# A change to a kernel

A Trainium2 kernel in raw Bass. Each change is traced through the code before it is run; then its result is given, and at the end why.

## The inputs

From the reference program:

~~~python
kernel_name = 'mk_sandwich_d1_jaxref_r4_68f5f3'
_drawn_inputs = setup_inputs
def setup_inputs(seed: int=0):
    np.random.seed(seed)
    _w = jnp.asarray
    def _L0_attn_setup():
        import jax, jax.numpy as jnp
        import numpy as np
        import math
        B, S, E, H = (4, 512, 256, 16)
        HD = E // H
        key = jax.random.key(seed)
        k1, k2, k3 = jax.random.split(key, 3)
        Q = jax.random.normal(k1, (B, S, E), dtype=jnp.float32)
        W_packed = jax.random.normal(k2, (E, 3 * E), dtype=jnp.float32) * (1.0 / math.sqrt(E))
        b_packed = jnp.zeros((3 * E,), dtype=jnp.float32)
        W_out = jax.random.normal(k3, (E, E), dtype=jnp.float32) * (1.0 / math.sqrt(E))
        b_out = jnp.zeros((E,), dtype=jnp.float32)
        return {'Q': Q, 'W_packed': W_packed, 'b_packed': b_packed, 'W_out': W_out, 'b_out': b_out}
    _L0_attn_in = _L0_attn_setup()
    def _L0_ffn_setup():
        import jax, jax.numpy as jnp
        import numpy as np
        B, M, D = (4, 512, 256)
        N, P = (64, 32)
        key = jax.random.key(seed)
        k1, k2, k3, k4 = jax.random.split(key, 4)
        x = jax.random.normal(k1, (B, M, D), dtype=jnp.float32)
        phi = jax.random.normal(k2, (D, N, P), dtype=jnp.float32) * (1.0 / np.sqrt(D))
        W = jax.random.normal(k3, (N, D, D), dtype=jnp.float32) * (1.0 / np.sqrt(D))
        b = jax.random.normal(k4, (N, D), dtype=jnp.float32) * 0.01
        return {'x': x, 'phi': phi, 'W': W, 'b': b}
    _L0_ffn_in = _L0_ffn_setup()
    _d = {'L0_attn_Q': _L0_attn_in['Q'], 'L0_attn_W_packed': _L0_attn_in['W_packed'], 'L0_attn_b_packed': _L0_attn_in['b_packed'], 'L0_attn_W_out': _L0_attn_in['W_out'], 'L0_attn_b_out': _L0_attn_in['b_out'], 'L0_ffn_phi': _L0_ffn_in['phi'], 'L0_ffn_W': _L0_ffn_in['W'], 'L0_ffn_b': _L0_ffn_in['b']}
    _x0 = _d['L0_attn_Q']
    _d['L0_attn_Q'] = jax.random.normal(jax.random.fold_in(jax.random.key(seed), 1), (8, 1024, 256), dtype=_x0.dtype)
    del _x0
    return _d
def setup_inputs(seed=0):
    import zlib
    import numpy as np
    out = dict(_drawn_inputs(seed))
    spreads = {'L0_attn_b_packed': (0.0, 0.1), 'L0_attn_b_out': (0.0, 0.1)}
    factors = {}
    for name, (base, spread) in spreads.items():
        noise = np.random.default_rng([zlib.crc32(name.encode()), seed]).standard_normal(out[name].shape)
        drawn = base * np.exp(spread * noise) if base else spread * noise
        out[name] = jnp.asarray(drawn.astype(out[name].dtype))
    for name, factor in factors.items():
        out[name] = (out[name] * factor).astype(out[name].dtype)
    return out
~~~

## The kernel

This version passes the check below. Parts that the changes do not touch are left out, as marked.

~~~python
from contextlib import ExitStack
import concourse.bass as bass
from concourse import mybir
F32 = mybir.dt.float32
BF16 = mybir.dt.bfloat16
F32R = mybir.dt.float32r
ACT = mybir.ActivationFunctionType
ALU = mybir.AluOpType
AX = mybir.AxisListType
P = 128
HALF = 512
EPS = 1e-5
NEG = -3.0e38
HEADS, HD, QUAD = 16, 16, 4
# ... lines 15 to 20 left out
ONE = 1
# ... lines 22 to 28 left out
    def sb(self, name, shape, dt=F32):
        return self.stack.enter_context(self.nc.sbuf_tensor(f"{self.prefix}_{name}", shape, dt))
    def ps(self, name, shape, dt=F32):
        return self.stack.enter_context(self.nc.psum_tensor(f"{self.prefix}_{name}", shape, dt))
    def sem(self, name):
        s = self.stack.enter_context(self.nc.semaphore(f"{self.prefix}_{name}"))
        self.all_sems.append(s)
        return s
# ... lines 37 to 44 left out
class Steps:
    def __init__(self, eng, sem, base, per_body=None):
        self.eng, self.sem, self.base, self.n, self.per_body = eng, sem, base, 0, per_body
# ... lines 48 to 51 left out
    def wait(self):
        self.eng.wait_ge(self.sem, ONE + self.base + self.n)
    def end(self):
        assert self.per_body == self.n, (self.per_body, self.n)
def flat(ap):
    return ap.rearrange("p a b -> p (a b)")
def load_constants(nc, place, ident, identb, mask):
    made = place.sem("made")
    place.start_sems()
    with nc.Block() as block:
        @block.gpsimd
        def _(pool):
            pool.memset(ident[:, :], 0.0).then_inc(made, 1)
            pool.memset(mask[:, :], 0.0).then_inc(made, 1)
# ... lines 66 to 71 left out
            pool.tensor_copy(identb[:, :], ident[:, :]).then_inc(made, 1)
            pool.wait_ge(made, ONE + 5)
class Moments:
# ... lines 75 to 80 left out
    def of(self, dve, step, rows, columns):
        st = self.stats
        for i, t in enumerate(rows):
            step.done(dve.bn_stats(st[:, i, :], t))
        step.wait()
        step.done(dve.tensor_tensor(self.mean2[:, :], st[:, :, 1], st[:, :, 4], ALU.add))
        step.done(dve.tensor_tensor(self.diff[:, :], st[:, :, 1], st[:, :, 4], ALU.subtract))
        step.done(dve.tensor_tensor(self.dev[:, :], st[:, :, 2], st[:, :, 5], ALU.add))
        step.wait()
        step.done(dve.scalar_tensor_tensor(out=self.square[:, :], in0=self.diff[:, :], scalar=columns / 4, in1=self.diff[:, :],
                                           op0=ALU.mult, op1=ALU.mult))
        step.done(dve.tensor_scalar(self.mean[:, :], self.mean2[:, :], 0.5 * self.sign, None, ALU.mult))
        step.wait()
        step.done(dve.tensor_tensor(self.dev[:, :], self.dev[:, :], self.square[:, :], ALU.add))
# ... lines 95 to 105 stand in the diff
    return not isinstance(u, int) or u >= n
def is_unit(u, units):
    return not isinstance(u, int) or 0 <= u < units
def project_qkv(nc, x, w_packed, b_packed, ident, parts_out, v_out):
    B, S, E = x.shape
    HALVES, NT, ET = S // HALF, HALF // P, E // P
# ... lines 112 to 114 left out
    with Place(nc, "qkv") as place:
        sb, ps, sem, sems = place.sb, place.ps, place.sem, place.sems
# ... lines 117 to 122 left out
        xnT = [sb(f"xnT{k}", [P, ET, HALF]) for k in range(2)]
        moments = [Moments(place, f"x{k}", NT) for k in range(2)]
        rstd = [sb(f"rstd{k}", [P, NT]) for k in range(2)]
        qk = [sb(f"qk{c}", [P, HALF]) for c in range(QKT)]
        rest = [sb(f"rest{c}", [P, HALF]) for c in range(QKT)]
        parts = [[sb(f"parts{k}{c}", [P, 3, HALF], BF16) for c in range(QKT)] for k in range(2)]
        v_ones = [sb(f"v_ones{k}", [P, NT, HEADS, 2 * HD]) for k in range(2)]
        turned = [ps(f"turned{t}", [P, HALF]) for t in range(ET)]
# ... lines 131 to 146 left out
        with nc.Block() as block:
# ... lines 148 to 162 left out
                def body(u, j, i):
                    k = j % 2
                    if is_unit(u + AHEAD, UNITS):
                        if at_least(u, 1):
                            sp.wait_ge(xn_ready, ONE + u)
                        load(i, j + AHEAD)
                    columns = u * HALF if isinstance(u, int) else sp.snap(u * HALF)
                    for c in range(QKT):
                        sp.wait_ge(part2_ready, ONE + QKT * u + c + 1)
                        sp.dma_start(parts_out[:, c * P:(c + 1) * P, bass.ds(columns, HALF)].rearrange("i p n -> p i n"),
                                     parts[k][c][:, :, :]).then_inc(parts_stored[k], 16)
                    sp.wait_ge(v_ready, ONE + 2 * u + 2)
                    sp.dma_start(v_out[bass.ds(i * (NBUF // HALVES) + j // HALVES, 1), :, j % HALVES * NT:(j % HALVES + 1) * NT, :]
                                 .rearrange("o p t n -> (o p) t n"),
                                 v_ones[k][:, :, :, :].rearrange("p t h d -> p t (h d)")).then_inc(v_stored[k], 16)
# ... lines 178 to 182 left out
            def _(pool):
# ... lines 184 to 192 left out
                def body(u, j, i):
                    k = j % 2
                    for c in range(QKT):
                        if c == 1 and (is_unit(u + 2, UNITS)):
                            root(u + 2, k)
                        pool.wait_ge(part1_ready, ONE + QKT * u + c + 1)
                        pool.tensor_tensor(parts[k][c][:, 2, :], rest[c][:, :], parts[k][c][:, 1, :], ALU.subtract).then_inc(part2_ready, 1)
                rounds(pool, body, UNITS, NBUF)
            @block.vector
            def _(dve):
# ... lines 203 to 223 left out
                def body(u, j, i):
# ... lines 225 to 227 left out
                    for c in range(QKT):
# ... lines 229 to 231 left out
                        dve.tensor_tensor(rest[c][:, :], qk[c][:, :], parts[k][c][:, 0, :], ALU.subtract).then_inc(rest_ready, 1)
# ... lines 233 to 258 left out
                def body(u, j, i):
                    k = j % 2
                    for c in range(QKT):
                        act.wait_ge(qk_ps_ready, ONE + QKT * u + c + 1)
                        if at_least(u, 1):
                            act.wait_ge(rest_ready, ONE + QKT * u - QKT + c + 1)
                        act.activation(qk[c][:, :], qk_ps[c][:, :], ACT.Identity, bias=b_qk[:, c:c + 1]).then_inc(qk_ready, 1)
                        if c == 0 and at_least(u, 2):
                            act.wait_ge(parts_stored[k], ONE + 16 * QKT * stored_before(i, j))
                        act.wait_ge(qk_ready, ONE + QKT * u + c + 1)
                        act.activation(parts[k][c][:, 0, :], qk[c][:, :], ACT.Copy).then_inc(part0_ready, 1)
                    if is_unit(u + 1, UNITS):
                        turned_away(u + 1, (j + 1) % 2)
# ... lines 272 to 284 left out
                def body(u, j, i):
                    k = j % 2
                    pe.wait_ge(xnT_ready, ONE + u + 1)
                    for c in range(QKT):
                        if at_least(u, 1):
                            pe.wait_ge(qk_ready, ONE + QKT * u - QKT + c + 1)
                        for e in range(ET):
                            ins = pe.matmul(qk_ps[c][:, :], w[:, e, c * P:(c + 1) * P], xnT[k][:, e, :],
                                            start=(e == 0), stop=(e == ET - 1))
                        ins.then_inc(qk_ps_ready, 1)
                    if is_unit(u + 1, UNITS):
                        turn(u + 1, (j + 1) % 2)
                    for t in range(NT):
                        if t % 2 == 0 and at_least(u, 1):
                            pe.wait_ge(v_ready, ONE + 2 * u - 2 + t // 2 + 1)
                        for e in range(ET):
                            ins = pe.matmul(v_ps[t // 2][:, t % 2, :], xnT[k][:, e, t * P:(t + 1) * P], w[:, e, 2 * E:3 * E],
                                            start=(e == 0), stop=(e == ET - 1))
                        if t % 2:
                            ins.then_inc(v_ps_ready, 1)
                rounds(pe, body, UNITS, NBUF)
def attend(nc, parts_in, v_in, identb, mask, out_T, inverse_out):
    B, _, KT, _ = v_in.shape
    S = KT * P
    HPAD = 2 * HD
    VW = QUAD * HPAD
    with Place(nc, "att") as place:
        sb, ps, sem, sems = place.sb, place.ps, place.sem, place.sems
# ... lines 313 to 319 stand in the diff
        o_sb = sb("o_sb", [P, 2, HALF])
        den, inverse = sb("den", [P, P]), sb("inverse", [P, P])
        QT = S // P
        mx = sb("mx", [P, QUAD, QT])
# ... lines 324 to 327 left out
        row_ps = [ps(f"row_ps{i}", [P, 2, HALF]) for i in range(2)]
        NCOL = 3
        col_ps = [ps(f"col_ps{i}", [P, HALF]) for i in range(NCOL)]
        o_ps = ps("o_ps", [P, HALF])
# ... lines 332 to 334 left out
        ones_ready, ones_copied, gate_open = sem("ones_ready"), sem("ones_copied"), sem("gate_open")
        row_ready, row_used = sems("row_ready", 2), sems("row_used", 2)
# ... lines 337 to 355 left out
        def wait_exp(eng, q, k):
            n = k * QUAD + QUAD - 1
            eng.wait_ge(col_used[n % NCOL], ONE + COLS * q + n // NCOL + 1)
# ... lines 359 to 364 left out
        def paced_rows():
            marks, at = [], 0
# ... lines 367 to 384 left out
        def chunks_of(g):
            qt, heads = groups[g]
# ... lines 387 to 390 left out
        def use(q, gi):
            return RING * q + gi // 2
# ... lines 393 to 404 left out
        with nc.Block() as block:
            @block.sync
            def _(sp):
                def load(q, g, b, used=True):
# ... lines 409 to 411 left out
                    for rows, parts, base in ((q_rows[g], Q_PART, 0), (k_rows[g], K_PART, HEADS * HD)):
                        for i, part in enumerate(parts):
                            src = parts_in[part, base + g * QUAD * HD:base + (g + 1) * QUAD * HD, tokens]
                            sp.dma_start(rows[i * HD:(i + 1) * HD, :, :],
                                         src.rearrange("(h r) n -> r h n", r=HD)).then_inc(loaded[g], 16)
# ... lines 417 to 419 left out
                def load_shift(q, g):
                    sp.wait_ge(row_used[0], ONE + turn_use(q) + 1)
                    sp.dma_start(q_rows[g][SCORE_ROWS:SCORE_ROWS + SHIFT_ROWS, :, :],
                                 shift_T[:, :]).then_inc(shift_loaded[g], 16)
                def store(q, g, b):
                    sp.wait_ge(o_out, ONE + 2 * q + 2)
                    sp.dma_start(out_T.rearrange("b r n -> (b r) n")[bass.ds(q * P, P), :], flat(o_sb[:, :, :])
# ... lines 427 to 433 left out
                def store_inverse(b):
                    sp.wait_ge(inverse_made, ONE + b + 1)
                    sp.dma_start(inverse_out[b].rearrange("h (c n) -> (h c) n", n=P), inverse[:, :]).then_inc(inverse_stored, 16)
                def body(b, g, two, three):
                    q = b * NQUAD + g
                    if b > 0 and g == 1:
                        load_den(b - 1)
                    if b > 0 and g == 3:
                        store_inverse(b - 1)
                    if three:
                        load(q + 3, (g + 3) % NQUAD, b + (g + 3) // NQUAD)
                    if not (b == B - 1 and g == NQUAD - 1):
                        load_shift(q + 1, (g + 1) % NQUAD)
                    store(q, g, b)
                quad_loop(sp, body)
                load_den(B - 1)
                store_inverse(B - 1)
# ... lines 451 to 457 stand in the diff
                    q = b * NQUAD + g
                    for k in range(NB):
                        _, first, width, diagonal = block_columns(k)
                        i = k % NPROB
                        if diagonal:
                            pool.wait_ge(gate_open, ONE + 1 + GATES * q + gates_before(k))
                            wait_exp(pool, q, k)
                            pool.tensor_tensor(gate[:, 1:2], gate[:, 0:1], gate[:, 0:1], ALU.add).then_inc(gate_open, 1)
                            pool.affine_select(out=probs[i][:, :, 0:P], in_=probs[i][:, :, 0:P], compare_op=ALU.is_ge, fill=0.0,
                                               base=0, pattern=[[0, QUAD], [1, P]], channel_multiplier=-1).then_inc(probs_masked[i], 1)
                quad_loop(pool, body)
            @block.scalar
            def _(act):
                def exponentials(q, k):
                    _, first, width, diagonal = block_columns(k)
                    i = k % NPROB
                    act.wait_ge(probs_used[i], ONE + BLKS * q + k // NPROB)
                    for h in range(QUAD):
# ... lines 476 to 478 left out
                        ins = act.activation(probs[i][:, h, 0:width], col_ps[slot][:, 0:width], ACT.Exp, scale=float(HD) ** -0.5)
                        ins.then_inc(col_used[slot], 1)
                def evacuate(q, n):
                    k = (KT, NB)[n] - 1
# ... lines 483 to 489 stand in the diff
                    exponentials(0, k)
                def body(b, g, two, three):
                    q = b * NQUAD + g
                    for (ahead, k), kv in ORDER:
                        if not ahead or two or g == NQUAD - 2:
                            exponentials(q + ahead, k)
                        if kv == KT - 1:
                            evacuate(q, 0)
                    evacuate(q, 1)
                quad_loop(act, body)
            @block.vector
            def _(dve):
                def reduce_group(q, gi, before):
                    qt, heads = groups[gi]
# ... lines 504 to 514 stand in the diff
                def turn_shift(before):
                    g, b = before
                    dve.wait_ge(shift_loaded[g], ONE + 16 * b)
                    return dve.tensor_copy(shift_T[:, :], row_ps[0][TURNED].bitcast(BF16))
                def invert(b):
# ... lines 520 to 522 left out
                    dve.reciprocal(inverse[:, :], den[:, :]).then_inc(inverse_made, 1)
                def split_maxima(q):
                    dve.wait_ge(row_used[0], ONE + use(q, NG - 2) + 1)
                    dve.wait_ge(row_used[1], ONE + use(q, NG - 1) + 1)
                    step = Steps(dve, dve_step, q * DVE_QUAD, DVE_QUAD)
                    mxf = flat(mx[:, :, :])
                    step.done(dve.tensor_scalar(shift[:, 0, :], mxf, -1.0, None, ALU.mult))
                    step.done(dve.tensor_scalar(neg[:, :], mxf, -1.0, None, ALU.mult))
                    step.wait()
                    step.done(dve.tensor_tensor(neg_rest[:, :], neg[:, :], shift[:, 0, :], ALU.subtract))
                    step.wait()
                    step.done(dve.tensor_copy(shift[:, 1, :], neg_rest[:, :]))
                    step.wait()
# ... lines 536 to 541 stand in the diff
                for gi in range(NG):
                    reduce_group(1, gi, (0, 0))
                split_maxima(1)
                def body(b, g, two, three):
                    q = b * NQUAD + g
                    before = (g, b + 1)
                    if b > 0 and g == 2:
                        invert(b - 1)
                    if two:
                        for gi in range(NG):
                            reduce_group(q + 2, gi, before)
                        split_maxima(q + 2)
                    elif g == NQUAD - 2:
                        dve.wait_ge(row_ready[0], ONE + turn_use(q + 1) + 1)
                        turn_shift(before).then_inc(row_used[0], 1)
# ... lines 557 to 559 left out
            def _(pe):
                def row_chunk(q, g, n):
                    gi, part = n // 2, n % 2
                    qt, heads = groups[gi]
                    slot = gi % 2
                    h, bank, k0, width, last = chunks_of(gi)[part]
# ... lines 566 to 577 stand in the diff
                        ins.then_inc(row_ready[slot], 1)
                def turn(q):
                    pe.wait_ge(shift_ready, ONE + q + 1)
                    return pe.transpose(row_ps[0][TURNED].bitcast(BF16), shift[:, :, :].rearrange("p a b -> p (a b)"), identb[:, :])
# ... lines 582 to 584 left out
                def scores(q, g, k, h):
                    q0, _, width, _ = block_columns(k)
# ... lines 587 to 589 left out
                    pe.matmul(col_ps[slot][:, 0:width], k_rows[g][0:SCORE_ROWS + SHIFT_ROWS, h, kt * P:(kt + 1) * P],
                              q_rows[g][0:SCORE_ROWS + SHIFT_ROWS, h, q0:q0 + width], start=True, stop=True
                              ).then_inc(col_ready[slot], 1)
                def pv(q, g, b, k):
                    c, kt = blocks[k]
                    _, first, width, diagonal = block_columns(k)
# ... lines 596 to 600 left out
                    if diagonal:
# ... lines 602 to 605 left out
                    for h in range(QUAD):
                        ins = pe.matmul(o_ps[h * HPAD:(h + 1) * HPAD, first:HALF], v_ones[g][:, kt, h * HPAD:(h + 1) * HPAD],
                                        probs[i][:, h, 0:width], start=(kt == 0), stop=last, skip_group_check=True)
                    ins.then_inc(probs_used[i], 1)
                def body(b, g, two, three):
                    q = b * NQUAD + g
                    g2, b2 = (g + 2) % NQUAD, b + (g + 2) // NQUAD
                    if two:
                        pe.wait_ge(loaded[g2], ONE + 16 * 12 * (b2 + 1))
                    done = 0
                    for n, ((ahead, k), kv) in enumerate(ORDER):
                        if not two and g == NQUAD - 2 and n == 0:
                            pe.wait_ge(row_used[0], ONE + turn_use(q + 1))
                            turn(q + 1).then_inc(row_ready[0], 1)
                        for h in range(QUAD):
                            if not ahead:
                                scores(q, g, k, h)
                            elif two or g == NQUAD - 2:
                                if k == 0 and h == 0:
                                    pe.wait_ge(shift_loaded[(g + 1) % NQUAD], ONE + 16 * (b + (g + 1) // NQUAD + 1))
                                scores(q + 1, (g + 1) % NQUAD, k, h)
                            if two:
                                rows_until(q + 2, g2, done, PACE[n * QUAD + h])
                                done = PACE[n * QUAD + h]
# ... lines 630 to 636 stand in the diff
                pe.wait_ge(shift_loaded[0], ONE + 16)
                pe.wait_ge(ones_copied, ONE + NQUAD - 1)
                for k in range(PV_LAG):
# ... lines 640 to 642 left out
def close_attention(nc, x, att_T, w_out, b_out, ident, inverse_in, x1_out, res, phi):
    B, S, E = x.shape
    HALVES, NT, ET = S // HALF, HALF // P, E // P
# ... lines 646 to 649 left out
    with Place(nc, "close") as place:
        sb, ps, sem, sems = place.sb, place.ps, place.sem, place.sems
# ... lines 652 to 659 left out
        num = [sb(f"num{j}", [P, ET, HALF]) for j in range(NBUF)]
# ... lines 661 to 672 left out
        h_ready = sem("h_ready")
# ... lines 674 to 680 left out
        with nc.Block() as block:
            @block.sync
            def _(sp):
# ... lines 684 to 688 left out
                def load_num(u):
# ... lines 690 to 693 left out
                    if u >= NBUF:
                        sp.wait_ge(h_ready, ONE + u - NBUF + 1)
                    for t in range(ET):
                        sp.dma_start(num[k][:, t, :], rows[t, :, 0:HD, :]).then_inc(num_ready[k], 16)
                        sp.dma_start(inv[k][:, t, :], inverses[t].unsqueeze(1).to_broadcast([TB, HD, HALF])).then_inc(num_ready[k], 16)
# ... lines 699 to 728 left out
            def _(pool):
# ... lines 730 to 732 left out
                def divide(u):
                    k = u % NBUF
                    pool.wait_ge(num_ready[k], ONE + 64 * (u // NBUF + 1))
                    pool.tensor_tensor(num[k][:, :, :], num[k][:, :, :], inv[k][:, :, :], ALU.mult).then_inc(att_ready, 1)
                def root(i, u):
# ... lines 738 to 743 left out
                    pool.tensor_tensor(start[i][k][:, :], moments[i][k].mean[:, :], rstd[i][k][:, :], ALU.mult).then_inc(start_ready[i], 1)
# ... lines 745 to 754 left out
            def _(dve):
# ... lines 756 to 759 left out
                dve.tensor_tensor(bo_rest[:, :], bo[:, :], bo_part[:, 0, 0, :], ALU.subtract).then_inc(bo_step, 1)
# ... lines 761 to 763 left out
                dve.tensor_tensor(bo_part[:, 2, :, :], twice(bo_rest), bo_part[:, 1, :, :], ALU.subtract).then_inc(bo_step, 1)
                def stats(i, u, step):
                    k = u % 2
                    if i == 0:
                        dve.wait_ge(h_ready, ONE + u + 1)
# ... lines 769 to 775 left out
                for u in range(UNITS + 1):
# ... lines 777 to 780 left out
                    if before:
# ... lines 782 to 784 left out
                        dve.tensor_tensor(x1[k][:, :, :], x1[k][:, :, :], xs[k][:, :, :], ALU.add).then_inc(x1_ready, 1)
# ... lines 786 to 814 left out
            def _(pe):
                def project(u):
# ... lines 817 to 827 left out
                    ins.then_inc(h_ready, 1)
# ... lines 829 to 845 left out
def dispatch_and_experts(nc, res, x, phi, w_exp, b_exp, ident, y_out, logits_out):
    B, S, E = x.shape
    _, NEXP, SLOTS = phi.shape
    ET, MT = E // P, S // P
    CHUNKS = NEXP * SLOTS // P
# ... lines 851 to 854 left out
    with Place(nc, "disp") as place:
        sb, ps, sem, sems = place.sb, place.ps, place.sem, place.sems
# ... lines 857 to 859 left out
        total = sb("total", [P, P])
        inverse = [sb(f"inverse{i}", [P, P]) for i in range(2)]
# ... lines 862 to 881 left out
        USES = ([("L", 0), ("L", 2), ("L", 3), ("L", 4), ("L", 6)],
                [("L", 1), ("Y", 1), ("Y", 0), ("L", 5), ("L", 7)])
        def use(c, what, i):
            slot = next(r for r in range(2) if (what, i) in USES[r])
            seen, at = USES[slot], c if what == "L" else c + 1
            logits_only = [x for x in seen if x[0] == "L"]
            if isinstance(at, int) and at == 0:
                return slot, logits_only.index((what, i))
            if isinstance(at, int) and at == CHUNKS:
# ... lines 891 to 899 stand in the diff
            @block.sync
            def _(sp):
                def load_experts(c):
# ... lines 903 to 906 left out
                def store(c):
                    slot, n = use(c, "Y", 0)
# ... lines 909 to 913 left out
                def store_logits(c, t):
                    slot, n = use(c, "L", t)
# ... lines 916 to 919 left out
                def body(c, before):
                    for t in range(STORE_AT):
                        store_logits(c, t)
                    if before:
                        store(c - 1)
                    load_experts(c)
                    for t in range(STORE_AT, MT):
                        store_logits(c, t)
                chunk_loop(sp, body, lambda: store(CHUNKS - 1))
                sp.wait_ge(y_stored, ONE + 16 * STORES * CHUNKS)
                for i in range(2):
                    sp.wait_ge(logits_stored[i], ONE + 16 * CHUNKS * MT // 2)
            @block.vector
            def _(dve):
                PER_CHUNK = 3 * MT
                buf = lambda t: probs[t % NPROB][:, :, :]
                def logits(c, t, step):
# ... lines 937 to 944 left out
                    dve.tensor_tensor(buf(t), ring[slot][:, :, :], batch_max[:, :].unsqueeze(1).to_broadcast([P, B, P]),
                                      ALU.subtract).then_inc(shifted, 1)
                    dve.tensor_reduce(step_max[:, :], ring[slot][:, :, :], AX.X, ALU.max).then_inc(logits_read, 1)
                    dve.wait_ge(logits_read, ONE + n + 1)
                    step.done(dve.tensor_tensor(row_max[:, t, :], row_max[:, t, :], step_max[:, :], ALU.max))
                def sums(c, t, step):
# ... lines 951 to 957 left out
                    dve.reciprocal(inverse[t % 2][:, :], total[:, :]).then_inc(inverse_ready, 1)
                def add_bias(c, j):
# ... lines 960 to 965 left out
                    dve.tensor_tensor(y_sb[:, two, :, :], sums, bias[:, two, :].unsqueeze(2).to_broadcast([P, PER // 2, SIDES, E]),
                                      ALU.add).then_inc(ring_used[slot], 1)
                def body(c, before):
                    step = Steps(dve, dve_step, 1 + c * PER_CHUNK, PER_CHUNK)
                    for t in range(MT):
                        if before and t == 3:
                            add_bias(c - 1, 1)
                        logits(c, t, step)
                        sums(c, t, step)
                        if before and t == 3:
                            add_bias(c - 1, 0)
                    step.end()
                dve.memset(row_max[:, :, :], NEG).then_inc(dve_step, 1)
# ... lines 979 to 983 left out
            def _(act):
# ... lines 985 to 989 left out
                def keep(c, t):
                    slot, _ = use(c, "L", t)
                    act.wait_ge(logits_read, ONE + MT * c + t + 1)
                    if not (isinstance(c, int) and c == 0 and t < 2):
                        act.wait_ge(logits_stored[t % 2], ONE + 16 * (c * (MT // 2) + t // 2))
                    act.activation(kept[t % 2][:, :, :], ring[slot][:, :, :], ACT.Copy).then_inc(ring_used[slot], 1)
                def body(c, before):
                    for t in range(MT):
                        act.wait_ge(shifted, ONE + MT * c + t + 1)
                        act.activation(probs[t % NPROB][:, :, :], probs[t % NPROB][:, :, :], ACT.Exp).then_inc(exp_ready, 1)
                        keep(c, t)
                        if before and t == 1:
                            slots_away(c - 1)
                def last():
                    slots_away(CHUNKS - 1)
                chunk_loop(act, body, last)
            @block.gpsimd
            def _(pool):
                def body(c, before):
                    for t in range(MT):
                        n = MT * c + t
# ... lines 1011 to 1019 stand in the diff
                    slot, n = use(c, "L", t)
                    pe.wait_ge(ring_used[slot], ONE + n)
                    for b in range(B):
                        for e in range(ET):
                            ins = pe.matmul(ring[slot][:, b, :], xfT[:, e, b * S + t * P:b * S + (t + 1) * P],
                                            phi_sb[:, e, bass.ds(c * P, P)], start=(e == 0), stop=(e == ET - 1), skip_group_check=True)
                    ins.then_inc(ring_ready[slot], 1)
                def slots(c, t):
# ... lines 1028 to 1031 left out
                    for e in range(ET):
                        for b in range(B):
                            ins = pe.matmul(slots_ps[:, e, b, :], xf[:, b * MT + t, e * P:(e + 1) * P], probs[t % NPROB][:, b, :],
                                            start=(t == 0 and b * P % HALF == 0), stop=(t == MT - 1), skip_group_check=True)
                    ins.then_inc(slots_ready, 1)
                def experts(c, j):
                    pe.wait_ge(w_ready, ONE + 16 * LOADS * (c + 1))
                    pe.wait_ge(slots_out, ONE + c + 1)
                    slot, n = use(c, "Y", j)
# ... lines 1041 to 1050 left out
                def body(c, before):
                    logits(c, 0)
                    if before:
                        slots(c - 1, MT - 2)
                    logits(c, 1)
                    if before:
                        slots(c - 1, MT - 1)
                    logits(c, 2)
                    if before:
                        experts(c - 1, 1)
                    slots(c, 0)
                    logits(c, 3)
                    if before:
                        experts(c - 1, 0)
                    slots(c, 1)
                    for t in range(4, MT):
                        logits(c, t)
                        slots(c, t - 2)
                def last():
                    slots(CHUNKS - 1, MT - 2)
                    slots(CHUNKS - 1, MT - 1)
                    for j in (1, 0):
                        experts(CHUNKS - 1, j)
                chunk_loop(pe, body, last)
def combine(nc, logits, row_max, y_in, x1, ident, out):
    B, CHUNKS, _, E = y_in.shape
    S = x1.shape[1]
    MT, HALVES, NT = S // P, S // HALF, HALF // P
    TILES, UNITS = B * MT, B * HALVES
    SIDES = 2
    SIDE = CHUNKS // SIDES
    GROUP = 4
    GROUPS = CHUNKS // GROUP
    NROW = 4
    with Place(nc, "comb") as place:
        sb, ps, sem, sems = place.sb, place.ps, place.sem, place.sems
        neg = sb("neg", [P, MT, B])
        rows = [sb(f"rows{i}", [P, CHUNKS, P]) for i in range(NROW)]
        total = sb("total", [P, NROW])
        inverse = sb("inverse", [P, NROW])
# ... lines 1091 to 1098 stand in the diff
        rstd = sb("rstd", [P, NT])
        moments = Moments(place, "h", NT)
        mean, ve = moments.mean, moments.ve
        turned = [ps(f"turned{i}", [P, SIDE, P]) for i in range(SIDES)]
        o_ps = [ps(f"o_ps{i}", [P, HALF]) for i in range(2)]
        const_ready, neg_ready = sem("const_ready"), sem("neg_ready")
        rows_ready = sems("rows_ready", NROW)
        exp_ready, inverse_ready = sem("exp_ready"), sem("inverse_ready")
        turned_ready, hi_ready, lo_ready, used = (sem(n) for n in ("turned_ready", "hi_ready", "lo_ready", "used"))
# ... lines 1108 to 1125 stand in the diff
            def _(sp):
                def load_rows(b, t):
                    if t >= MT:
                        if isinstance(b, int) and b == B - 1:
                            return
                        b, t = b + 1, t - MT
                    if not (isinstance(b, int) and b == 0 and t < NROW):
                        sp.wait_ge(turned_ready, ONE + SIDES * (MT * b + t - NROW) + SIDES)
                    sp.dma_start(rows[t % NROW][:, :, :].rearrange("p c n -> p (c n)"),
                                 logits[bass.ds(b, 1), t * P:(t + 1) * P, :].rearrange("o p n -> (o p) n")).then_inc(rows_ready[t % NROW], 16)
                def load_y(b, g):
                    if isinstance(b, int) and b >= B:
                        return
                    if at_least(b, 1) or g >= 2:
                        sp.wait_ge(y_split, ONE + GROUPS * b + g - 1)
                    sp.dma_start(y_raw[g % 2][:, :, :], y_in[bass.ds(b, 1), g * GROUP:(g + 1) * GROUP, :, :].rearrange("o c p e -> p (o c) e")
                                 ).then_inc(y_ready[g % 2], 16)
                def tokens(a, b, s):
                    return a[bass.ds(b, 1), s * HALF:(s + 1) * HALF, :].rearrange("o (t p) e -> p (o t) e", p=P)
# ... lines 1145 to 1158 left out
                def body(b, j):
                    for t in range(MT):
                        if t == 0:
                            if at_least(b, 1):
                                store(b - 1, 0)
                            load_x1(b, 0)
                        if t == NT:
                            if at_least(b, 1):
                                store(b - 1, 1)
                            load_x1(b, 1)
                        if t % 2 == 0:
                            load_y(b + 1, t // 2)
                        load_rows(b, t + NROW)
# ... lines 1172 to 1177 left out
            def _(act):
                def exponentials(b, t):
                    if t >= MT:
                        if isinstance(b, int) and b == B - 1:
                            return
                        b, t = b + 1, t - MT
                    n, k = MT * b + t, t % NROW
                    act.wait_ge(rows_ready[k], ONE + 16 * (b * (MT // NROW) + t // NROW + 1))
                    if not (isinstance(b, int) and b == 0 and t < NROW):
                        act.wait_ge(inverse_ready, ONE + n - NROW + 1)
                    act.activation(rows[k][:, :, :], rows[k][:, :, :], ACT.Exp, bias=neg[:, t, bass.ds(b, 1)],
                                   accum_out=total[:, k:k + 1]).then_inc(exp_ready, 1)
                def high(b, t, s):
                    m = SIDES * (MT * b + t) + s
                    act.wait_ge(turned_ready, ONE + m + 1)
                    if not (isinstance(b, int) and b == 0 and t == 0):
                        act.wait_ge(used, ONE + m - SIDES + 1)
                    act.activation(hi[s][:, :, :], turned[s][:, :, :], ACT.Copy).then_inc(hi_ready, 1)
                def quotient(b, t):
                    if t < 0:
                        if isinstance(b, int) and b == 0:
# ... lines 1199 to 1201 left out
                    act.wait_ge(inverse_ready, ONE + n + 1)
                    act.wait_ge(used, ONE + SIDES * n + SIDES)
                    s = t // NT
# ... lines 1205 to 1211 stand in the diff
                def body(b, j):
                    for t in range(MT):
                        high(b, t, 0)
                        quotient(b, t - 1)
                        high(b, t, 1)
                        exponentials(b, t + 2)
# ... lines 1218 to 1220 left out
            def _(pool):
                pool.memset(minus_half[:, :], -0.5).then_inc(const_ready, 1)
                pool.wait_ge(const_ready, ONE + 1)
                with pool.Fori(0, B) as b:
                    for s in range(HALVES):
# ... lines 1226 to 1230 left out
                        pool.tensor_tensor(h[s][:, :, :], h[s][:, :, :], x1_sb[s][:, :, :], ALU.add).then_inc(out_ready, 1)
            @block.vector
            def _(dve):
                def split_y(b, g, k):
                    if isinstance(b, int) and b >= B:
                        return
                    r = GROUPS * b + g
# ... lines 1238 to 1247 stand in the diff
                    if not (isinstance(b, int) and b == 0 and t < NROW):
                        dve.wait_ge(h_ready, ONE + n - NROW + 1)
                    dve.reciprocal(inverse[:, k:k + 1], total[:, k:k + 1]).then_inc(inverse_ready, 1)
                def low(b, t, s):
                    m = SIDES * (MT * b + t) + s
                    dve.wait_ge(hi_ready, ONE + m + 1)
                    dve.tensor_tensor(lo[s][:, :, :], turned[s][:, :, :], hi[s][:, :, :].bitcast(F32), ALU.subtract).then_inc(lo_ready, 1)
                def statistics(u, s):
                    step = Steps(dve, dve_step, u * STEPS, STEPS)
                    dve.wait_ge(h_ready, ONE + NT * u + NT)
# ... lines 1258 to 1261 left out
                def normalise(u, s):
                    dve.wait_ge(rstd_ready, ONE + u + 1)
                    for t in range(NT):
                        ins = dve.tensor_scalar(h[s][:, t, :], h[s][:, t, :], mean[:, t:t + 1], rstd[:, t:t + 1],
                                                ALU.subtract, ALU.mult)
                    ins.then_inc(hn_ready, 1)
                dve.tensor_scalar(neg[:, :, :], row_max[:, :, :], -1.0, None, ALU.mult).then_inc(neg_ready, 1)
                for g in range(GROUPS):
                    split_y(0, g, 0)
                def body(b, j):
                    for t in range(MT):
                        u, s = HALVES * b + t // NT - 1, (t // NT - 1) % HALVES
                        before = t >= NT or at_least(b, 1)
                        invert(b, t)
# ... lines 1276 to 1287 stand in the diff
            def _(pe):
                def turn(b, t, s):
                    if t >= MT:
                        if isinstance(b, int) and b == B - 1:
# ... lines 1292 to 1296 left out
                    if not (isinstance(b, int) and b == 0 and t == 0):
                        pe.wait_ge(lo_ready, ONE + SIDES * n - SIDES + s + 1)
                    for c in range(SIDE):
                        ins = pe.transpose(turned[s][:, c, :], rows[t % NROW][:, s * SIDE + c, :], ident[:, :])
                    ins.then_inc(turned_ready, 1)
                def products(b, t, s, k):
                    n = MT * b + t
                    pe.wait_ge(lo_ready, ONE + SIDES * n + s + 1)
                    if t == 0:
                        pe.wait_ge(y_split, ONE + GROUPS * b + (s + 1) * GROUPS // SIDES)
                    if s == 0 and not (isinstance(b, int) and b == 0 and t < 2):
# ... lines 1308 to 1316 stand in the diff
                def body(b, j):
                    for t in range(MT):
                        for s in range(SIDES):
                            products(b, t, s, j)
                            turn(b, t + 1, s)
                batches(pe, body)
def block_kernel(nc, x, w_packed, b_packed, w_out, b_out, phi, w_exp, b_exp, out):
    B, S, E = x.shape
    scratch = lambda name, shape, dt=F32: nc.dram_tensor(name, shape, dt).ap()
    parts = scratch("parts", (3, 2 * E, B * S), BF16)
    v_ones = scratch("v_ones", (B, P, S // P, 2 * E))
    att_T = scratch("att_T", (B, 2 * E, S))
    x1 = scratch("x1", (B, S, E))
    inverse = scratch("inverse", (B, HEADS, S))
    logits = scratch("logits", (B, S, phi.shape[1] * phi.shape[2]))
    y = scratch("y", (B, phi.shape[1] * phi.shape[2] // P, P, E))
    with Place(nc, "all") as place:
        ident = place.sb("ident", [P, P])
        identb = place.sb("identb", [P, P], BF16)
        with Place(nc, "mask") as m:
            mask = m.sb("mask", [P, P])
            load_constants(nc, place, ident, identb, mask)
            project_qkv(nc, x, w_packed, b_packed, ident, parts, v_ones)
            attend(nc, parts, v_ones, identb, mask, att_T, inverse)
# ... lines 1341 to 1363 left out
~~~

## The check

Each version is built for the chip and then run in the instruction-level simulator with its race detector on. The run must end, and the outputs must be finite and agree with the reference within bounds. A version can fail by a data race, a semaphore race, a deadlock, NaN or inf, wrong values, a read of memory that it has not written, or a refusal by the build. The simulator fills memory that was never written with NaN and refuses most reads of bytes that still belong to an earlier tile. The race detector takes semaphore waits and drains, with what follows from them, as order. Queue order serves between TensorE's matmuls and transposes, except in the row-tile case below; on another engine it does not order a compute instruction's write after an earlier compute instruction's read, whatever the distance. It also counts as data races, when nothing orders them, two engines on one PSUM bank and 32-partition quadrant, reads included; two matmuls from different row tiles of one tiling mode into one bank and quadrant; and two Pool instructions in which different Q7 cores both read or both write the same 16 partitions, the cores being counted from each operand's start partition. A wait on an engine's compute instruction covers its earlier compute instructions. Most reads of SBUF or PSUM bytes last written under another tensor's name are refused, padding included.

## Change 1, to the kernel above

~~~diff
--- before.py
+++ after.py
@@ -95,11 +95,8 @@
         step.wait()
         return dve.tensor_scalar(self.ve[:, :], self.dev[:, :], 1.0 / columns, EPS, ALU.mult, ALU.add)
 def rounds(eng, body, total, per, extra=0):
-    for j in range(per):
-        body(j, j, 0)
-    with eng.Fori(1, total // per - 1) as i:
-        for j in range(per):
-            body(per * i + j, j, i)
+    for u in range(total - per):
+        body(u, u % per, u // per)
     for j in range(per + extra):
         body(total - per + j, j, total // per - 1)
 def at_least(u, n):
@@ -313,7 +310,8 @@
         q_rows = [sb(f"q{g}", [P, QUAD, S], BF16) for g in range(NQUAD)]
         k_rows = [sb(f"k{g}", [P, QUAD, S], BF16) for g in range(NQUAD)]
         v_ones = [sb(f"v{g}", [P, KT, VW]) for g in range(NQUAD)]
-        maskb = sb("maskb", [P, P], BF16)
+        wide_mask = sb("wide_mask", [P, S], BF16)
+        masked_rows = [sb(f"masked_rows{i}", [P, S], BF16) for i in range(2)]
         gate = sb("gate", [1, 2])
         NPROB = 4
         probs = [sb(f"probs{i}", [P, QUAD, HALF]) for i in range(NPROB)]
@@ -451,7 +449,8 @@
                 sp.wait_ge(inverse_stored, ONE + 16 * B)
             @block.gpsimd
             def _(pool):
-                pool.tensor_copy(maskb[:, :], mask[:, :]).then_inc(ones_ready, 1)
+                pool.memset(wide_mask[:, 0:S - P], 0.0).then_inc(ones_ready, 1)
+                pool.tensor_copy(wide_mask[:, S - P:S], mask[:, :]).then_inc(ones_ready, 1)
                 pool.memset(gate[:, :], 0.0).then_inc(gate_open, 1)
                 pool.wait_ge(gate_open, ONE + 1)
                 def body(b, g, two, three):
@@ -483,7 +482,7 @@
                     act.wait_ge(probs_used[k % NPROB], ONE + BLKS * q + k // NPROB + 1)
                     act.wait_ge(o_stored, ONE + 16 * q)
                     act.activation(o_sb[:, 1 - n, :], o_ps[:, :], ACT.Copy).then_inc(o_out, 1)
-                act.wait_ge(ones_ready, ONE + 2)
+                act.wait_ge(ones_ready, ONE + 3)
                 for g in range(1, NQUAD):
                     act.activation(ones_rows(g), ones_rows(0), ACT.Copy).then_inc(ones_copied, 1)
                 for k in range(PV_LAG):
@@ -504,11 +503,12 @@
                     n = (qt + 1) * P
                     slot = gi % 2
                     dve.wait_ge(row_ready[slot], ONE + use(q, gi) + 1)
-                    if len(heads) == 2:
-                        src, dst = row_ps[slot][:, :, 0:n], mx[:, heads[0]:heads[0] + 2, qt]
-                    else:
-                        src, dst = flat(row_ps[slot][:, :, :])[:, 0:n], mx[:, heads[0], qt:qt + 1]
-                    ins = dve.tensor_reduce(dst, src, AX.X, ALU.max)
+                    if not (isinstance(q, int) and q == 0 and gi < 2):
+                        dve.wait_ge(row_used[slot], ONE + use(q, gi))
+                    for i, h in enumerate(heads):
+                        src = row_ps[slot][:, i, 0:n] if len(heads) == 2 else flat(row_ps[slot][:, :, :])[:, 0:n]
+                        ins = dve.tensor_tensor_reduce(masked_rows[slot][:, i * HALF:i * HALF + n], src, wide_mask[:, S - n:S], 1.0, NEG, ALU.add, ALU.max,
+                                                       mx[:, h, qt:qt + 1])
                     if before is not None and gi == TURN_AT:
                         ins = turn_shift(before)
                     ins.then_inc(row_used[slot], 1)
@@ -536,6 +536,7 @@
                     step.end()
                     dve.tensor_tensor(shift[:, 2, :], neg_rest[:, :], shift[:, 1, :], ALU.subtract).then_inc(shift_ready, 1)
                 dve.memset(ones_rows(0), TWO_ONES).then_inc(ones_ready, 1)
+                dve.wait_ge(ones_ready, ONE + 3)
                 for gi in range(NG):
                     reduce_group(0, gi, None)
                 split_maxima(0)
@@ -566,12 +567,8 @@
                     if part == 0:
                         pe.wait_ge(row_used[slot], ONE + use(q, gi))
                     dst = row_ps[slot][:, bank, 0:width]
-                    diagonal = k0 + width == (qt + 1) * P
                     ins = pe.matmul(dst, q_rows[g][0:SCORE_ROWS, h, qt * P:(qt + 1) * P], k_rows[g][0:SCORE_ROWS, h, k0:k0 + width],
                                     start=True, stop=True)
-                    if diagonal:
-                        ins = pe.matmul(row_ps[slot][:, bank, width - P:width], identb[:, :], maskb[:, :],
-                                        start=False, stop=True, skip_group_check=True)
                     if part == 1:
                         if gi == TURN_AT and not (isinstance(q, int) and q == 0):
                             ins = turn(q - 1)
@@ -630,7 +627,7 @@
                         pv(q, g, b, kv)
                     assert not two or done == 2 * NG
                 PACE = paced_rows()
-                pe.wait_ge(ones_ready, ONE + 2)
+                pe.wait_ge(ones_ready, ONE + 3)
                 for g in range(2):
                     pe.wait_ge(loaded[g], ONE + 16 * 12)
                     rows_until(g, g, 0, 2 * NG)
@@ -891,9 +888,8 @@
                 seen = [x for x in seen if x[0] != "L"]
             return slot, (at - 1) * len(USES[slot]) + len(logits_only) + seen.index((what, i))
         def chunk_loop(eng, body, last):
-            body(0, False)
-            with eng.Fori(1, CHUNKS) as c:
-                body(c, True)
+            for c in range(CHUNKS):
+                body(c, c > 0)
             last()
         place.start_sems()
         with nc.Block() as block:
@@ -1011,9 +1007,8 @@
                         pool.wait_ge(inverse_ready, ONE + n + 1)
                         pool.tensor_tensor(probs[t % NPROB][:, :, :], probs[t % NPROB][:, :, :],
                                            inverse[t % 2][:, :].unsqueeze(1).to_broadcast([P, B, P]), ALU.mult).then_inc(probs_ready, 1)
-                body(0, False)
-                with pool.Fori(1, CHUNKS) as c:
-                    body(c, True)
+                for c in range(CHUNKS):
+                    body(c, c > 0)
             @block.tensor
             def _(pe):
                 def logits(c, t):
@@ -1091,8 +1086,7 @@
         hi = [sb(f"hi{i}", [P, SIDE, P], F32R) for i in range(SIDES)]
         lo = [sb(f"lo{i}", [P, SIDE, P], F32R) for i in range(SIDES)]
         y_raw = [sb(f"y_raw{i}", [P, GROUP, E]) for i in range(2)]
-        y_hi = [sb(f"y_hi{i}", [P, CHUNKS, E], F32R) for i in range(2)]
-        y_lo = [sb(f"y_lo{i}", [P, CHUNKS, E], F32R) for i in range(2)]
+        y_both = [sb(f"y_both{i}", [P, CHUNKS, 2, E], F32R) for i in range(2)]
         x1_sb = [sb(f"x1{i}", [P, NT, E]) for i in range(HALVES)]
         h = [sb(f"h{i}", [P, NT, E]) for i in range(HALVES)]
         minus_half = sb("minus_half", [P, NT])
@@ -1108,18 +1102,13 @@
         y_ready = sems("y_ready", 2)
         y_hi_ready, y_split = sem("y_hi_ready"), sem("y_split")
         x1_ready, o_stored = sems("x1_ready", HALVES), sems("o_stored", HALVES)
-        h_ready = sem("h_ready")
+        half_ready, h_ready = sem("half_ready"), sem("h_ready")
         ve_ready, rstd_ready, hn_ready, out_ready = sem("ve_ready"), sem("rstd_ready"), sem("hn_ready"), sem("out_ready")
         dve_step = sem("dve_step")
         STEPS = NT + Moments.STEPS
         def batches(eng, body):
-            for j in range(2):
-                body(j, j)
-            with eng.Fori(1, B // 2 - 1) as i:
-                for j in range(2):
-                    body(2 * i + j, j)
-            for j in range(2):
-                body(B - 2 + j, j)
+            for b in range(B):
+                body(b, b % 2)
         place.start_sems()
         with nc.Block() as block:
             @block.sync
@@ -1205,7 +1194,7 @@
                     if t % NT == 0 and at_least(b, 1):
                         act.wait_ge(o_stored[s], ONE + 16 * b)
                     act.activation(h[s][:, t % NT, :], o_ps[t % 2][:, 0:E], ACT.Copy, scale=inverse[:, t % NROW:t % NROW + 1]
-                                   ).then_inc(h_ready, 1)
+                                   ).then_inc(half_ready, 1)
                 act.wait_ge(neg_ready, ONE + 1)
                 exponentials(0, 0)
                 exponentials(0, 1)
@@ -1238,10 +1227,20 @@
                     dve.wait_ge(y_ready[g % 2], ONE + 16 * (b * (GROUPS // 2) + g // 2 + 1))
                     if at_least(b, 2):
                         dve.wait_ge(used, ONE + SIDES * MT * (b - 1))
-                    part = lambda a: a[k][:, g * GROUP:(g + 1) * GROUP, :]
-                    dve.tensor_copy(part(y_hi), y_raw[g % 2][:, :, :]).then_inc(y_hi_ready, 1)
+                    part = lambda i: y_both[k][:, g * GROUP:(g + 1) * GROUP, i, :]
+                    dve.tensor_copy(part(0), y_raw[g % 2][:, :, :]).then_inc(y_hi_ready, 1)
                     dve.wait_ge(y_hi_ready, ONE + r + 1)
-                    dve.tensor_tensor(part(y_lo), y_raw[g % 2][:, :, :], part(y_hi).bitcast(F32), ALU.subtract).then_inc(y_split, 1)
+                    dve.tensor_tensor(part(1), y_raw[g % 2][:, :, :], part(0).bitcast(F32), ALU.subtract).then_inc(y_split, 1)
+                def add_low(b, t):
+                    if t < 0:
+                        if isinstance(b, int) and b == 0:
+                            return
+                        b, t = b - 1, t + MT
+                    n = MT * b + t
+                    dve.wait_ge(half_ready, ONE + n + 1)
+                    part = h[t // NT][:, t % NT, :]
+                    dve.scalar_tensor_tensor(out=part, in0=o_ps[t % 2][:, E:2 * E], scalar=inverse[:, t % NROW:t % NROW + 1], in1=part,
+                                             op0=ALU.mult, op1=ALU.add).then_inc(h_ready, 1)
                 def invert(b, t):
                     n, k = MT * b + t, t % NROW
                     dve.wait_ge(exp_ready, ONE + n + 1)
@@ -1276,12 +1275,14 @@
                         low(b, t, 0)
                         if t % NT == 1 and before:
                             statistics(u, s)
+                        add_low(b, t - 1)
                         low(b, t, 1)
                         if t % NT == 2 and before:
                             normalise(u, s)
                         if t % 2:
                             split_y(b + 1, t // 2, (j + 1) % 2)
                 batches(dve, body)
+                add_low(B - 1, MT - 1)
                 statistics(UNITS - 1, HALVES - 1)
                 normalise(UNITS - 1, HALVES - 1)
             @block.tensor
@@ -1308,9 +1309,10 @@
                         pe.wait_ge(h_ready, ONE + n - 1)
                     for c in range(SIDE):
                         at = s * SIDE + c
-                        for p, q in ((hi, y_hi), (hi, y_lo), (lo, y_hi)):
-                            ins = pe.matmul(o_ps[t % 2][:, 0:E], p[s][:, c, :], q[k][:, at, :],
-                                            start=(at == 0 and p is hi and q is y_hi), stop=(at == CHUNKS - 1 and p is lo))
+                        pe.matmul(o_ps[t % 2][:, :], hi[s][:, c, :], y_both[k][:, at, :, :].rearrange("p i e -> p (i e)"),
+                                  start=(at == 0), stop=(at == CHUNKS - 1), skip_group_check=True)
+                        ins = pe.matmul(o_ps[t % 2][:, 0:E], lo[s][:, c, :], y_both[k][:, at, 0, :],
+                                        start=False, stop=(at == CHUNKS - 1), skip_group_check=True)
                     ins.then_inc(used, 1)
                 for s in range(SIDES):
                     turn(0, 0, s)
~~~

### Trace

1. Hunks in order.
- `rounds`: `Fori` becomes a Python loop; `(u, j, i)` become ints.
- `attend` buffers: `maskb` goes; `wide_mask` [128,1024] and `masked_rows` 2x[128,1024], all BF16, arrive.
- Pool start: memset of columns 0:896 and copy to 896:1024, each incrementing `ones_ready`.
- ACT, DVE and PE wait on `ones_ready` for `ONE + 3`.
- `reduce_group`: one `tensor_tensor_reduce` per head, with a new `row_used` wait.
- `row_chunk`: the mask matmul goes.
- `chunk_loop` and the Pool loop of dispatch: unrolled.
- `combine`: `y_both` [P,16,2,256] F32R x2, new `half_ready`, unrolled `batches`, `add_low` on DVE, one 512-column matmul plus one 256-column matmul per chunk.

2. `rounds`. Does the unrolled list repeat or skip a unit? For project, total = 8*2 = 16. The first loop gives u = 0..16-per-1 with j = u % per, i = u // per; the tail gives the last `per`. The old register form had u = per*i + j, the same triple. `is_unit` and `at_least` return the exact answer for ints, where registers gave True for the same middle units. `columns` and `bass.ds` already took ints in the first and last trips. `stored_before` is left out; it was already called with ints. Equal.

3. Space in attend: q and k rows take 8 KiB x 8 = 64 KiB, v 16 KiB, probs 32 KiB, small parts about 10 KiB. Growth is 6144 - 256 bytes, far from 208 KiB.

4. `ones_ready`. Increments: DVE memset 1, Pool 2. The value `ONE + 3` is the sum of all, so no subset can meet the wait. Every printed wait was raised to it. Pool waits for nothing before these two instructions, so DVE, ACT and PE cannot stall there. The Pool writes are disjoint columns with start partition 0, so each core keeps its own partitions. `mask` stays allocated, since `attend` runs inside its Place.

5. Mask values. The old code added `identb.T @ maskb` = mask to the last 128 columns of the diagonal chunk. The new one adds `wide_mask[:, S - n:S]`. For qt=0, n=128: slice 896:1024 is exactly mask. For qt=3, n=512: 512:1024, zeros for 384 columns and then mask. For qt=7, n=1024: all columns, mask last. Those are the diagonal columns in each case, and partition = query row as before. BF16 zeros and the BF16 mask match the old `maskb`. The maximum may differ by rounding, but it is a shift that cancels between numerator and denominator.

6. Operands of `tensor_tensor_reduce`. `in0` is PSUM fp32, `in1` SBUF bf16, so there is one PSUM tensor input, as the Trainium skill's PSUM page requires. Output goes to SBUF bf16, the statistic to `mx` F32. Output width: two heads use 0:n and 512:512+n with n <= 512; one head uses 0:n <= 1024. In bounds. The initial value `NEG` loses to the unmasked diagonal score. The argument order of this builder cannot be seen; read as scale, initial, op0, op1, accumulator, it is coherent.

7. Does `masked_rows[slot]` get rewritten unordered? Each later use waits `row_used[slot] >= ONE + use(q, gi)`. At q=0, gi=2: use = 1, the increment by gi=0. At q=1, gi=0: use = RING, the last slot-0 group of q=0. At `TURN_AT` the increment sits on `turn_shift`, a later DVE instruction, and a wait on it covers the reduces. The two heads inside a group write disjoint columns. `split_maxima` waits on both final `row_used` counts before reading `mx`, which closes both reads.

8. PE rows. Removing the mask matmul drops no wait; `ins` is now the score matmul carrying `row_ready`, or `turn(q - 1)` at `TURN_AT`. PE reuses a bank only after `row_used`, now after the last head's reduce. No DVE/PE collision follows.

9. `chunk_loop`. `use(c, "Y", i)` with c=0 gives at=1, the general formula; c=14 gives at=15, general; c=15 gives at=16=CHUNKS, filtered, as `last()` already did. "L" with c=0 takes the early return, and c=15 the general formula. `keep` tests `c == 0`, not merely int. Ring counts are unchanged. The left-out bodies already saw int chunks.

10. `y_both` bytes: 16*2*256*4 = 32 KiB each, two are 64 KiB, equal to the four removed 16 KiB tensors. `split_y` writes part 0, waits `y_hi_ready`, reads it and writes part 1. Batch b=2 waits `used >= ONE + 16`, all 16 products of batch 0 that read `y_both[0]`. All outputs are F32R, so matmul operands have matching dtype.

11. Product arithmetic. `o_ps` [P,512] fp32 is one 2 KiB bank. At at=0 the wide matmul starts: it clears the bank's bits and writes all 512 columns. The lo matmul then has `start=False` and adds on 0:256. The left half sums hi*y_hi + lo*y_hi; the right half sums hi*y_lo. The old third start-less terms are all present. `used` rises once per side on the last matmul.

12. Who reads the bank? ACT `quotient(n)` waits `used >= ONE + 2n + 2`, reads 0:E, increments `half_ready`. DVE `add_low(n)` waits `half_ready >= ONE + n + 1`, reads E:2E. ACT and DVE are therefore in sequence on that bank. PE at n waits `h_ready >= ONE + n - 1`, meaning `add_low(n-2)` is done, and ACT's read with it. n=2 waits for 1; n=63 for 62. Ordered.

13. Deadlock? DVE trip n: `invert(n)`, `low(n,0)`, statistics, `add_low(n-1)`, `low(n,1)`. `invert(4)` waits `h_ready` 1, made in trip 1. `add_low(n-1)` needs `quotient(n-1)`, which needs `used` 2n; those products need `low(n-1,1)`, already issued, and ACT reaches it after `high(n,0)`. PE `turn(n,0)` between them needs `lo_ready` 2n-1, issued too. No cycle.

14. Do the statistics now wait too early? At b=1, t=1: u=1, `h_ready` 8; `add_low(7)` ran at t=0. At b=0, t=5: u=0 needs 4; `add_low(3)` ran at t=4. The last unit needs 64, and `add_low(B - 1, MT - 1)` stands just before it. ACT's rewriting of h at t=4 of b=1 waits `o_stored[1]`; that unit is normalised at t=2. Fine.

15. `inverse[k]`: rewritten by `invert(n)` after `h_ready >= n-3`, which follows both ACT's and `add_low`'s reads of slot n-4. `scalar_tensor_tensor` has one PSUM tensor, one SBUF tensor and an SBUF pointer scalar, output identical to in1: legal.

16. Weighing: no fault was found. The riskiest new access is DVE's read of `o_ps[..][:, E:2E]`, closed by `half_ready` against ACT and `h_ready` against PE. The remaining doubt is the builder's treatment of `tensor_tensor_reduce`. The forecast is a pass.

Verdict before the run: it passes the check (chance of passing: 81 in 100).

### Result

The version passed the check. It also gave the right result on a Trainium2 chip.

## Why change 1 passed

A near version failed with a data race:

~~~text
RaceCondition: Single-core race (core 0)
WRITE(att_masked_row) without proper synchronization with prior op WRITE(att_masked_row) which is DVE instruction #434, but this WRITE is only synchronized with DVE instructions through #433.
[cut]
~~~

From that version to this one:

~~~diff
--- before.py
+++ after.py
@@ -312,5 +312,5 @@
         v_ones = [sb(f"v{g}", [P, KT, VW]) for g in range(NQUAD)]
         wide_mask = sb("wide_mask", [P, S], BF16)
-        masked_row = sb("masked_row", [P, S], BF16)
+        masked_rows = [sb(f"masked_rows{i}", [P, S], BF16) for i in range(2)]
         gate = sb("gate", [1, 2])
         NPROB = 4
@@ -504,7 +504,9 @@
                     slot = gi % 2
                     dve.wait_ge(row_ready[slot], ONE + use(q, gi) + 1)
+                    if not (isinstance(q, int) and q == 0 and gi < 2):
+                        dve.wait_ge(row_used[slot], ONE + use(q, gi))
                     for i, h in enumerate(heads):
                         src = row_ps[slot][:, i, 0:n] if len(heads) == 2 else flat(row_ps[slot][:, :, :])[:, 0:n]
-                        ins = dve.tensor_tensor_reduce(masked_row[:, 0:n], src, wide_mask[:, S - n:S], 1.0, NEG, ALU.add, ALU.max,
+                        ins = dve.tensor_tensor_reduce(masked_rows[slot][:, i * HALF:i * HALF + n], src, wide_mask[:, S - n:S], 1.0, NEG, ALU.add, ALU.max,
                                                        mx[:, h, qt:qt + 1])
                     if before is not None and gi == TURN_AT:
~~~

The easiest place to break is the output row of `tensor_tensor_reduce`, which nothing reads but every head writes. Three things keep these writes ordered or apart. `i * HALF` puts the two heads of a group in 0:n and 512:512+n with n at most 512. `masked_rows[slot]` separates neighbouring groups. `dve.wait_ge(row_used[slot], ONE + use(q, gi))` makes a group wait for the previous group on its slot: gi=2 of q=0 waits for one increment, made at the end of gi=0. PE already waits for the same `row_used` count before it refills the slot, and DVE waits for `row_ready` after that, so this order also follows without the new line.

The near version had one `masked_row[:, 0:n]` and no such wait. Its message names a DVE write of `att_masked_row` after DVE instruction #434, with order only through #433. The pair is the first two groups of q=0, gi=0 and gi=1, one head each and on different slots, both on 0:n; the message does not give source lines. The deciding rule comes from the message: a DVE write after a DVE write of the same bytes needs a wait, and queue order did not count.

In `combine`, the shared `o_ps` bank also holds. `half_ready` puts `add_low` after ACT's read, and PE's `h_ready` wait, `ONE + n - 1`, puts the next write to that bank after `add_low` of n-2.

The trace in hindsight. The forecast was right. Step 7 decided it: it found the disjoint columns, the two slots and the `row_used` wait, which are the lines that separate this version from the near one. Steps 12 to 14 close the `o_ps` bank and the new DVE work. Step 2 relied on the left-out `stored_before`, step 7 on the values of `RING` and `TURN_AT`, and step 9 on left-out bodies. Step 6 guessed the argument order of `tensor_tensor_reduce`; the pass and the right result on the chip settle that the instruction builds and serves here, which was the doubt left in step 16.

To carry over. When a reduce gains an elementwise output that nobody reads, check that output as a real write: successive VectorE instructions that write it need disjoint columns, separate buffers, or a semaphore wait or an explicit drain between them.
